# A change to a kernel

A Trainium2 kernel in raw Bass. Each change is traced through the code before it is run; then its result is given, and at the end why.

## The inputs

From the reference program:

~~~python
kernel_name = 'mk_macaron_d2_jaxref_r8_249a4c'
~~~

The reference program's inputs, by name, type and shape:

~~~text
L0_attn_x: float32 [2, 1024, 128]
L0_attn_W_qkv: float32 [384, 128]
L0_attn_W_out: float32 [128, 128]
L0_attn_b_out: float32 [128]
L0_ffn_Wqkv: float32 [6, 128, 3072]
L0_ffn_q_scale: float32 [6, 64]
L0_ffn_k_scale: float32 [6, 64]
L0_ffn_Wo: float32 [6, 1024, 128]
L0_ffn_ln_g: float32 [6, 128]
L0_ffn_ln_b: float32 [6, 128]
L0_ffn_W1: float32 [6, 128, 682]
L0_ffn_b1: float32 [6, 682]
L0_ffn_W2: float32 [6, 341, 128]
L0_ffn_b2: float32 [6, 128]
L1_attn_w_q: float32 [128, 128]
L1_attn_w_k: float32 [128, 128]
L1_attn_w_v: float32 [128, 128]
L1_attn_w_o: float32 [128, 128]
L1_attn_b_o: float32 [128]
L1_attn_ln_g: float32 [128]
L1_attn_ln_b: float32 [128]
L1_ffn_w_router: float32 [8, 128]
L1_ffn_w_fc: float32 [8, 64, 128]
L1_ffn_w_proj: float32 [8, 128, 64]
~~~

## The kernel

This version passes the check below. Parts that the changes do not touch are left out, as marked.

~~~python
from contextlib import ExitStack
import concourse.bass as bass
from concourse import mybir
ALU = mybir.AluOpType
ACT = mybir.ActivationFunctionType
AX = mybir.AxisListType
F32 = mybir.dt.float32
F32R = mybir.dt.float32r
BF16 = mybir.dt.bfloat16
I32 = mybir.dt.int32
P = 128
D = 128
HALF = D // 2
BATCH = 2
SEQ = 1024
TPB = SEQ // P
TILES = BATCH * TPB
DEPTH = 6
HEADS = 16
DH = 64
RH = DH // 2
WIN = 32
INNER = HEADS * DH
BLK = P // WIN
NWIN = 2 * WIN
DI = int(D * 4 * 2 / 3)
FC = [(0, P), (P, P), (2 * P, DI - 2 * P)]
LAST = DI - 2 * P
SLOTS = 20
NEG = -1e35
LN_EPS = 1e-5
LIN_EPS = 1e-6
PAIRS = HEADS // 2
NT = DEPTH * TILES
NG = NT // 4
NE = 8
EH = 64
H2 = 16
DK = D // H2
GQ = 4
NKB = SEQ // P
def slot(t):
    return t + 1 + (t >> 3)
STAGES = [("macaron", 0), ("linear", 0), ("macaron", 1), ("experts", 0), ("attention", 0), ("experts", 1)]
PARTS = dict(projected=4, squared=4, turned=4, v_projected=2, v_kept=2, qk_turned=4, qk_kept=4, added=2, summed=2,
             qk_rotated=2, p_turned=2, pT_kept=2, aT_kept=2, unit_gate=3, unit_up=3, gelu=3, gated=3)
FIRST_STEP, STEPS = -3, NT + 10
NEWTON = 11
MAGIC = 1597463007.0
class Counts:
    def __init__(self, macaron):
        self.macaron = macaron
    def part(self, n, name, i=0):
        return PARTS.get(name, 1) * (self.macaron * NT + n) + i + 1
    def group(self, g, name, i=0):
        return PARTS.get(name, 1) * (self.macaron * NG + g) + i + 1
    def step(self, s):
        return self.macaron * STEPS + s - FIRST_STEP + 1
    def mixed(self, s):
        return self.macaron * (NT + 7) + s - FIRST_STEP + 1
def build(nc, x_in, W, const, maskc, out):
    with ExitStack() as ctx:
        def sb(name, shape, dt=F32):
            return ctx.enter_context(nc.sbuf_tensor(name, shape, dt))
        sems = {}
        def sem(name):
            if name not in sems:
                sems[name] = ctx.enter_context(nc.semaphore(name))
            return sems[name]
        psum = ctx.enter_context(nc.psum_tensor("psum", [P, 8, 512], F32))
        bank = [psum[:, i, :] for i in range(8)]
        X = sb("X", [P, SLOTS, D])
        Y = sb("Y", [P, TILES, D])
        ident = sb("ident", [P, P])
        shift1 = sb("shift1", [P, P])
        lastrow = sb("lastrow", [P, P])
        rope = sb("rope", [P, 4, TPB, DH])
        ropes = sb("ropes", [P, 4, TPB, DH])
        identb = sb("identb", [P, P], BF16)
        mask = sb("mask", [P, 2, NWIN], BF16)
        half = sb("half", [P, 32])
        eps = sb("eps", [P, TILES])
        spare = sb("spare", [P, 1])
        wqkv = [sb(f"wqkv{i}", [P, 3 * INNER]) for i in range(2)]
        wo = [sb(f"wo{i}", [P, PAIRS, D]) for i in range(2)]
# ... lines 86 to 101 left out
        V = [sb(f"V{i}", [P, 2, PAIRS, DH]) for i in range(3)]
# ... lines 103 to 110 left out
        zs = sb("zs", [P, 2, HALF])
# ... lines 112 to 115 left out
        gT = sb("gT", [P, 3, 512])
        def flat(buf):
            names = "abcde"[0:len(buf.shape) - 1]
            return buf if len(names) == 1 else buf.rearrange("p %s -> p (%s)" % (" ".join(names), " ".join(names)))
        raw_w = flat(turn1[:, :, :, :, :]).rearrange("p (m d) -> p m d", d=P)
        raw_r = zn
        masks = flat(turn2[:, :, :, :, :])[:, 0:2 * NWIN]
        sel = flat(turn2[:, :, :, :, :])[0:NE, 1024:1024 + 4 * P].rearrange("p (a b) -> p a b", a=4)
        quarter = flat(turn2[:, :, :, :, :])[:, 256:256 + P]
        LOADS = 16 * 24
        stt = sb("stt", [P, TILES, 6])
        mva = sb("mva", [P, TILES + 2, 2])
        rstda = sb("rstda", [P, TILES])
        wT = sb("wT", [P, 16, P])
        wrT = sb("wrT", [P, NE])
        bias = sb("bias", [P, 4, D])
        kvT = sb("kvT", [P, D])
        mixk = sb("mixk", [P, D + 1])
        ones = sb("ones", [P, 1])
# ... lines 135 to 148 left out
        def finish_phase(eng, n):
            eng.drain().then_inc(phase, 1)
            eng.wait_ge(phase, 4 * n)
        def finish_phase_dve(dve, n):
            finish_phase(dve, n)
            dve.memset(spare[:, :], 0.0)
        first_phase, n = [], 2
        for kind, _ in STAGES:
            first_phase.append(n)
            n += 2
        END = n - 1
        macaron_at = [first_phase[i] for i, (kind, _) in enumerate(STAGES) if kind == "macaron"]
        def bc(ap, n):
            return ap.unsqueeze(2).broadcast_to([ap.shape[0], ap.shape[1], n])
        def sync_program(sp):
            ld = sem("const_loaded")
            sp.dma_start(ident[:, :], const[:, 0:128]).then_inc(ld, 16)
            sp.dma_start(shift1[:, :], const[:, 128:256]).then_inc(ld, 16)
            sp.dma_start(lastrow[:, :], const[:, 256:384]).then_inc(ld, 16)
            sp.dma_start(rope[:, :, :, :].rearrange("p a t d -> p (a t d)"),
                         const[:, 384:384 + 4 * TPB * DH]).then_inc(ld, 16)
            xv = x_in.rearrange("b (s p) f -> p (b s) f", p=P)
            sp.dma_start(X[:, 1:TPB + 1, :], xv[:, 0:TPB, :]).then_inc(ld, 16)
            sp.dma_start(X[:, TPB + 2:2 * TPB + 2, :], xv[:, TPB:, :]).then_inc(ld, 16)
            sp.dma_start(masks, maskc[:, 0:2 * NWIN]).then_inc(ld, 16)
            for i, (name, m) in enumerate((("L0_attn_W_qkv", 3), ("L0_attn_W_out", 1), ("L1_attn_w_q", 1),
                                           ("L1_attn_w_k", 1), ("L1_attn_w_v", 1), ("L1_attn_w_o", 1))):
                at = [0, 3, 4, 5, 6, 7][i]
                sp.dma_start(raw_w[:, at:at + m, :], W[name].rearrange("(m p) d -> p m d", p=P)).then_inc(ld, 16)
            sp.dma_start(raw_w[:, 8:12, :], W["L1_ffn_w_fc"].rearrange("(m e) h d -> (e h) m d", m=4)).then_inc(ld, 16)
            sp.dma_start(raw_w[:, 12:16, :].rearrange("p m (e h) -> p (m e) h", e=2),
                         W["L1_ffn_w_proj"].rearrange("e d h -> d e h")).then_inc(ld, 16)
            sp.dma_start(raw_r[0:NE, :], W["L1_ffn_w_router"]).then_inc(ld, 16)
            for i, name in enumerate(("L0_attn_b_out", "L1_attn_b_o", "L1_attn_ln_g", "L1_attn_ln_b")):
                sp.dma_start(bias[:, i, :], W[name].partition_broadcast(P)).then_inc(ld, 16)
            sp.dma_start(erank[:, :], maskc[:, 2 * NWIN:2 * NWIN + NE]).then_inc(ld, 16)
            sp.dma_start(stackc[:, :], maskc[:, 2 * NWIN + NE:2 * NWIN + NE + 4]).then_inc(ld, 16)
            sp.dma_start(sel[:, :, :].rearrange("p a b -> p (a b)"),
                         maskc[0:NE, 2 * NWIN + NE + 4:2 * NWIN + NE + 4 + 4 * P]).then_inc(ld, 16)
            sp.dma_start(quarter, const[:, 384 + 4 * TPB * DH:384 + 4 * TPB * DH + P]).then_inc(ld, 16)
            for layer in range(2 * DEPTH):
                if layer >= 2:
                    at = Counts((layer - 2) // DEPTH)
                    done = (layer - 2) % DEPTH * TILES + TILES - 1
                    sp.wait_ge(sem("attn_out"), at.part(done, "attn_out"))
                load_attention_weights(sp, layer)
                if layer >= 2:
                    sp.wait_ge(sem("unit_out"), at.group(done // 4, "unit_out"))
                load_unit_weights(sp, layer)
            sp.wait_ge(phase, 4 * END)
            ov = out.rearrange("b (s p) f -> p (b s) f", p=P)
            sp.dma_start(ov[:, 0:TPB, :], X[:, 1:TPB + 1, :]).then_inc(sem("stored"), 16)
            sp.dma_start(ov[:, TPB:, :], X[:, TPB + 2:2 * TPB + 2, :]).then_inc(sem("stored"), 16)
            sp.wait_ge(sem("stored"), 32)
        AW = 4
        def load_attention_weights(sp, layer):
            i, s, of = layer % 2, sem("attn_weights%d" % (layer % 2)), layer % DEPTH
            sp.dma_start(wqkv[i][:, :], W["Wqkv"][of, :, :]).then_inc(s, 16)
            sp.dma_start(wo[i][:, :, :], W["Wo"][of, :, :].rearrange("(c p) f -> p c f", p=P)).then_inc(s, 16)
            sp.dma_start(qks[:, i, 0, :], W["q_scale"][of, :].partition_broadcast(P)).then_inc(s, 16)
            sp.dma_start(qks[:, i, 1, :], W["k_scale"][of, :].partition_broadcast(P)).then_inc(s, 16)
        UW = 12
        def load_unit_weights(sp, layer):
            i, s, of = layer % 2, sem("unit_weights%d" % (layer % 2)), layer % DEPTH
            sp.dma_start(w1[i][:, :], W["W1"][of, :, :]).then_inc(s, 16)
            sp.dma_start(w2[i][:, 0:2, :], W["W2"][of, 0:2 * P, :].rearrange("(c p) f -> p c f", p=P)).then_inc(s, 16)
            sp.dma_start(w2[i][0:LAST, 2, :], W["W2"][of, 2 * P:DI, :]).then_inc(s, 16)
            sp.dma_start(w2[i][LAST:LAST + 1, 2, :], W["b2"][of:of + 1, :]).then_inc(s, 16)
            sp.dma_start(lng[:, i:i + 1], W["ln_g"][of, :].unsqueeze(1)).then_inc(s, 16)
            sp.dma_start(lnb[:, i:i + 1], W["ln_b"][of, :].unsqueeze(1)).then_inc(s, 16)
            for h in range(2):
                for j, (c0, m) in enumerate(FC):
                    sp.dma_start(b1[0:m, i, 3 * h + j:3 * h + j + 1],
                                 W["b1"][of, h * DI + c0:h * DI + c0 + m].unsqueeze(1)).then_inc(s, 16)
        S_BANK, PT_BANK = (0, 1), (0, 1)
        QK_BANK, V_BANK, GATE_BANK, UP_BANK = (2, 3, 4, 2), (3, 4), (2, 3, 4), (2, 3, 4)
        OUT_BANK, TURN_BANK, WO_BANK, MIX_BANK, UNIT_BANK = (5, 6), (7, 5, 6, 7), 5, 6, 7
        SHIFT_AT, ZN_AT = P, 2 * P
        def on(n):
            return 0 <= n < NT
        def starts_batch(n):
            return n % TPB == 0
        def gate_group(s):
            return (s - 8) // 4 if s % 4 == 0 and 0 <= (s - 8) // 4 < NG else None
        def up_group(s):
            return gate_group(s - 1)
        def out_group(s):
            return gate_group(s - 2)
        def two_blocks(block, back):
            rows, cols = list(block.ap)
            return bass.AP(block.tensor, block.offset, [rows, [back, 2], cols])
        def macaron_pe(pe, c):
# ... lines 241 to 243 left out
            def refill(b, *by):
                for name, count in emptied.get(b, []):
                    pe.wait_ge(sem(name), count)
                emptied[b] = by
            def project_qk(n, q):
                b = QK_BANK[q]
                refill(b, ("turned", part(n, "turned", q)))
                w, a = q // 2, q % 2
                w0 = INNER * w + RH * a
                pe.matmul(bank[b][:, :], xT[:, n // TPB % 2, bass.ts(n % TPB, P)],
                          wqkv[n // TILES % 2][:, INNER * w:INNER * w + INNER].rearrange(
                              "p (h a d) -> p h a d", a=2, d=RH)[:, :, a, :],
                          start=True, stop=True).then_inc(sem("projected"), 1)
            def project_v(n, i):
                b = V_BANK[i]
                refill(b, ("v_kept", part(n, "v_kept", i)))
                t0 = P * (n % TPB) + 64 * i
                wv = wqkv[n // TILES % 2][:, 2 * INNER:3 * INNER].rearrange("p (h e d) -> p h e d", e=2, d=DH)
                for e in range(2):
                    mm = pe.matmul(bank[b][DH * e:DH * e + DH, :], xT[:, n // TPB % 2, t0:t0 + 64], wv[:, :, e, :],
                                   start=True, stop=True, skip_group_check=True)
                mm.then_inc(sem("v_projected"), 1)
            def turn_qk(n, i):
                w = i // 2
                b = TURN_BANK[i]
                refill(b, ("qk_kept", part(n, "qk_kept", i)))
                pe.wait_ge(sem("qk_rotated"), part(n, "qk_rotated", w))
                for j in range(4):
                    p = 4 * (i % 2) + j
                    mm = pe.transpose(bank[b][:, P * j:P * j + P], qkr[:, w, P * p:P * p + P], ident[:, :])
                mm.then_inc(sem("qk_turned"), 1)
            def scores(n):
                if on(n - 1):
                    pe.wait_ge(sem("pT_kept"), part(n - 1, "pT_kept", 1))
                pe.wait_ge(sem("qk_kept"), part(n, "qk_kept", 3))
                for e in range(2):
# ... lines 280 to 298 left out
            def attend(n, half):
                for i in range(4):
                    for blk in range(-1, 4):
                        for x in range(2):
# ... lines 303 to 307 left out
                            for e in range(2):
# ... lines 309 to 312 left out
                                mm = pe.matmul(bank[OUT_BANK[x]][DH * e:DH * e + DH, P * i + q0:P * i + q1],
                                               v[r0:r0 + WIN, blk // 2 % 2, p, :], pT[r0:r0 + WIN, p, q0:q1],
                                               start=first, stop=half == 1, skip_group_check=True)
                mm.then_inc(sem("attended" if half else "half_attended"), 1)
            def turn_p(n, i):
                b = PT_BANK[i]
                if i == 0:
                    pe.wait_ge(sem("normalised"), part(n, "normalised"))
                for j in range(4):
                    p = 4 * i + j
                    mm = pe.transpose(bank[b][:, P * j:P * j + P], prob[:, P * p:P * p + P], ident[:, :])
                mm.then_inc(sem("p_turned"), 1)
            def project_out(n):
                refill(WO_BANK, ("attn_added", part(n, "attn_added")))
                pe.wait_ge(sem("aT_kept"), part(n, "aT_kept", 1))
                for p in range(PAIRS):
                    mm = pe.matmul(bank[WO_BANK][:, 0:D], aT[:, p, :], wo[n // TILES % 2][:, p, :], start=(p == 0),
                                   stop=(p == PAIRS - 1))
                mm.then_inc(sem("attn_out"), 1)
            def step(s):
                x, u, k, t, o, v, z = s + 3, s + 2, s + 1, s, s - 1, s - 2, s - 4
                if on(t):
                    scores(t)
                if on(u):
                    if u % TILES == 0:
                        layer = DEPTH * c + u // TILES
                        pe.wait_ge(sem("attn_weights%d" % (layer % 2)), 16 * AW * (layer // 2 + 1))
                    pe.wait_ge(sem("xT_kept"), part(u, "xT_kept"))
                    for q in range(3):
                        project_qk(u, q)
                if on(o):
                    pe.wait_ge(sem("pT_kept"), part(o, "pT_kept", 1))
                    pe.wait_ge(sem("v_kept"), part(o, "v_kept", 1))
                    for i in range(2):
# ... lines 347 to 357 left out
                    turn_qk(k, 1)
                    turn_qk(k, 2)
                    project_v(k, 1)
                    turn_qk(k, 3)
                if on(t):
                    turn_p(t, 0)
                    turn_p(t, 1)
                if on(o):
                    project_out(o)
                if on(x) or on(v) or on(z):
                    b = MIX_BANK
                    filled = []
                    if on(x):
                        filled.append(("xT_kept", part(x, "xT_kept")))
                    if on(v):
                        filled.append(("shift_kept", part(v, "shift_kept")))
                    if on(z):
                        filled.append(("xnT_kept", part(z, "xnT_kept")))
                    refill(b, *filled)
                    if on(x):
                        if x >= TILES:
                            pe.wait_ge(sem("unit_added"), at.group((x - TILES) // 4, "unit_added"))
                        mm = pe.transpose(bank[b][:, 0:P], Y[:, x % TILES, :], ident[:, :])
                    if on(v):
                        pe.wait_ge(sem("attn_added"), part(v, "attn_added"))
                        m0 = bank[b][:, SHIFT_AT:SHIFT_AT + HALF]
                        first = starts_batch(v)
                        mm = pe.matmul(m0, shift1[:, :], Y[:, v % TILES, HALF:D], start=True, stop=first)
                        if not first:
                            mm = pe.matmul(m0, lastrow[:, :], Y[:, v % TILES - 1, HALF:D], start=False, stop=True)
                    if on(z):
                        pe.wait_ge(sem("unit_normed"), part(z, "unit_normed"))
                        mm = pe.transpose(bank[b][:, ZN_AT:ZN_AT + P], zn[:, :], ident[:, :])
                    mm.then_inc(sem("mixed"), 1)
                g = gate_group(s)
                if g is not None:
                    layer = DEPTH * c + g // 4
                    if g % 4 == 0:
                        pe.wait_ge(sem("unit_weights%d" % (layer % 2)), 16 * UW * (layer // 2 + 1))
                    pe.wait_ge(sem("xnT_kept"), part(4 * g + 3, "xnT_kept"))
                    for i, (c0, m) in enumerate(FC):
                        refill(GATE_BANK[i], ("gelu", at.group(g, "gelu", i)))
                        pe.matmul(bank[GATE_BANK[i]][0:m, :], w1[layer % 2][:, DI + c0:DI + c0 + m], xnT[:, g % 2, :],
                                  start=True, stop=True).then_inc(sem("unit_gate"), 1)
                g = up_group(s)
                if g is not None:
                    layer = DEPTH * c + g // 4
                    for i, (c0, m) in enumerate(FC):
                        refill(UP_BANK[i], ("gated", at.group(g, "gated", i)))
                        pe.matmul(bank[UP_BANK[i]][0:m, :], w1[layer % 2][:, c0:c0 + m], xnT[:, g % 2, :],
                                  start=True, stop=True).then_inc(sem("unit_up"), 1)
                g = out_group(s)
                if g is not None:
                    layer = DEPTH * c + g // 4
                    refill(UNIT_BANK, ("unit_added", at.group(g, "unit_added")))
                    for i in range(3):
                        m = P if i < 2 else LAST + 1
                        pe.wait_ge(sem("gated"), at.group(g, "gated", i))
                        for q in range(4):
                            mm = pe.matmul(bank[UNIT_BANK][:, P * q:P * q + P], gT[0:m, i, P * q:P * q + P],
                                           w2[layer % 2][0:m, i, :], start=(i == 0 and q == 0), stop=(i == 2),
                                           skip_group_check=True)
                    mm.then_inc(sem("unit_out"), 1)
            for s in range(FIRST_STEP, FIRST_STEP + STEPS):
                step(s)
        def four(b):
            return bank[b][:, :].rearrange("p (a b) -> p a b", a=4)
        def macaron_act(act, c):
            at = Counts(c)
            part, mixed = at.part, at.mixed
            def square(n, q):
                act.wait_ge(sem("projected"), part(n, "projected", q))
                if q % 2 == 0 and on(n - 1):
                    act.wait_ge(sem("summed"), part(n - 1, "summed", q // 2))
                act.activation(sq[:, q // 2, q % 2, :, :], bank[QK_BANK[q]][:, :].rearrange("p (h d) -> p h d", d=RH),
                               ACT.Square).then_inc(sem("squared"), 1)
            def keep_qk(n, i):
                act.wait_ge(sem("qk_turned"), part(n, "qk_turned", i))
                if i == 0 and on(n - 1):
                    act.wait_ge(sem("scores"), part(n - 1, "scores"))
                h0 = 4 * (i % 2)
                dst = qT[:, h0:h0 + 4, :] if i < 2 else kT[:, n % 2, h0:h0 + 4, :]
                act.activation(dst, four(TURN_BANK[i]), ACT.Copy).then_inc(sem("qk_kept"), 1)
            def keep_v(n, i):
                act.wait_ge(sem("v_projected"), part(n, "v_projected", i))
                act.activation(V[n % 3][:, i, :, :], bank[V_BANK[i]][:, :].rearrange("p (h d) -> p h d", d=DH),
                               ACT.Copy).then_inc(sem("v_kept"), 1)
            def step(s):
                x, u, k, t, o, v, z = s + 3, s + 2, s + 1, s, s - 1, s - 2, s - 4
                if on(u):
                    square(u, 0)
                    square(u, 1)
                if on(t):
                    act.wait_ge(sem("centred"), part(t, "centred"))
                    act.activation(prob[:, :], prob[:, :], ACT.Exp).then_inc(sem("exp_done"), 1)
                if on(u):
                    square(u, 2)
                if on(k):
                    keep_qk(k, 0)
                if on(o):
                    act.wait_ge(sem("attended"), part(o, "attended"))
                    for i in range(2):
                        act.activation(aT[:, 4 * i:4 * i + 4, :], four(OUT_BANK[i]), ACT.Copy).then_inc(
                            sem("aT_kept"), 1)
                if on(u):
                    square(u, 3)
                if on(k):
                    keep_v(k, 0)
                    keep_qk(k, 1)
                    keep_qk(k, 2)
                    keep_v(k, 1)
                    keep_qk(k, 3)
                if on(t):
                    for i in range(2):
                        act.wait_ge(sem("p_turned"), part(t, "p_turned", i))
                        act.activation(pT[:, 4 * i:4 * i + 4, :], four(PT_BANK[i]), ACT.Copy).then_inc(
                            sem("pT_kept"), 1)
                if on(x) or on(v) or on(z):
                    act.wait_ge(sem("mixed"), mixed(s))
                if on(x):
                    c0 = P * (x % TPB)
                    act.activation(xT[0:HALF, x // TPB % 2, c0:c0 + P], bank[MIX_BANK][0:HALF, 0:P], ACT.Copy)
                    act.activation(xT[HALF:D, x // TPB % 2, c0 + 1:c0 + P + 1], bank[MIX_BANK][HALF:D, 0:P],
                                   ACT.Copy).then_inc(sem("xT_kept"), 1)
                if on(v):
                    if on(v - 2):
                        act.wait_ge(sem("unit_normed"), part(v - 2, "unit_normed"))
                    act.activation(zs[:, v % 2, :], bank[MIX_BANK][:, SHIFT_AT:SHIFT_AT + HALF], ACT.Copy).then_inc(
                        sem("shift_kept"), 1)
                if on(z):
                    lay = (DEPTH * c + z // TILES) % 2
                    if z % TILES == 0:
                        layer = DEPTH * c + z // TILES
                        act.wait_ge(sem("unit_weights%d" % (layer % 2)), 16 * UW * (layer // 2 + 1))
                    act.activation(xnT[:, z // 4 % 2, P * (z % 4):P * (z % 4) + P], bank[MIX_BANK][:, ZN_AT:ZN_AT + P],
                                   ACT.Identity, bias=lnb[:, lay:lay + 1], scale=lng[:, lay:lay + 1]).then_inc(
                        sem("xnT_kept"), 1)
                g = gate_group(s)
                if g is not None:
                    lay = (DEPTH * c + g // 4) % 2
                    for i, (c0, m) in enumerate(FC):
                        act.wait_ge(sem("unit_gate"), at.group(g, "unit_gate", i))
                        act.activation(gel[0:m, i, :], bank[GATE_BANK[i]][0:m, :], ACT.Gelu,
                                       bias=b1[0:m, lay, 3 + i:4 + i]).then_inc(sem("gelu"), 1)
            for s in range(FIRST_STEP, FIRST_STEP + STEPS):
                step(s)
        def macaron_dve(dve, c):
            at = Counts(c)
            part, mixed = at.part, at.mixed
            def scale_ropes(layer):
                dve.wait_ge(sem("attn_weights%d" % (layer % 2)), 16 * AW * (layer // 2 + 1))
                for w in range(2):
                    for tr in range(2):
                        for i in range(2):
                            o = ropes[:, 2 * w + tr, :, RH * i:RH * i + RH]
                            f = qks[:, layer % 2, w, RH * (i ^ tr):RH * (i ^ tr) + RH]
                            e = dve.tensor_tensor(o, rope[:, 2 * w + tr, :, RH * i:RH * i + RH],
                                                  f.unsqueeze(1).broadcast_to([P, TPB, RH]), ALU.mult)
                            e.then_inc(sem("ropes_scaled"), 1)
                dve.wait_ge(sem("ropes_scaled"), 8 * (layer + 1))
            def rotate(n, q):
                w, a = q // 2, q % 2
                dve.wait_ge(sem("squared"), part(n, "squared", q))
                if on(n - 1) and a == 0:
                    dve.wait_ge(sem("qk_rotated"), part(n - 1, "qk_rotated", w))
                src = bank[QK_BANK[q]][:, :].rearrange("p (h d) -> p h d", d=RH)
                for tr in range(2):
                    dst = (turn1[:, w, a, :, :], turn2[:, w, 1 - a, :, :])[tr]
                    i = a ^ tr
                    tab = ropes[:, 2 * w + tr, n % TPB, RH * i:RH * i + RH]
                    e = dve.tensor_tensor(dst, src, tab.unsqueeze(1).broadcast_to([P, HEADS, RH]), ALU.mult)
                e.then_inc(sem("turned"), 1)
            def lengths(n, w):
                dve.wait_ge(sem("squared"), part(n, "squared", 2 * w + 1))
                dve.tensor_reduce(ss[:, 16 * w:16 * w + 16], sq[:, w, :, :, :].rearrange("p a h d -> p h a d"),
                                  AX.XY, ALU.add).then_inc(sem("summed"), 1)
            def step(s):
# ... lines 535 to 537 left out
                if on(t):
                    dve.wait_ge(sem("scores"), part(t, "scores"))
                    both = psum[:, S_BANK[0]:S_BANK[0] + 2, :].rearrange("p a b -> p (a b)")
                    dve.tensor_reduce(nmax[:, :], both.rearrange("p (h k) -> p h k", k=NWIN), AX.X, ALU.max,
                                      negate=True).then_inc(sem("maxima"), 1)
                    dve.wait_ge(sem("maxima"), part(t, "maxima"))
                    if on(t - 1):
                        dve.wait_ge(sem("p_turned"), part(t - 1, "p_turned", 1))
                    dve.tensor_tensor(prob[:, :].rearrange("p (h e k) -> p e h k", e=2, k=NWIN),
                                      both.rearrange("p (e h k) -> p e h k", e=2, k=NWIN),
                                      nmax[:, :].rearrange("p (e h) -> p e h", e=2).unsqueeze(3).broadcast_to(
                                          [P, 2, PAIRS, NWIN]), ALU.add).then_inc(sem("centred"), 1)
                if on(z):
                    dve.wait_ge(sem("rnorm"), at.step(s - 1))
                    if on(z - 1):
                        dve.wait_ge(sem("mixed"), mixed(s - 1))
                    dve.tensor_scalar(zn[:, 0:HALF], Y[:, z % TILES, 0:HALF], mv[:, 0:1], rn[:, 32:33], ALU.subtract,
                                      ALU.mult)
                    dve.tensor_scalar(zn[:, HALF:D], zs[:, z % 2, :], mv[:, 0:1], rn[:, 32:33], ALU.subtract,
                                      ALU.mult).then_inc(sem("unit_normed"), 1)
                if on(v):
                    dve.wait_ge(sem("shift_kept"), part(v, "shift_kept"))
                    dve.bn_stats(st6[:, 0, :], Y[:, v % TILES, 0:HALF])
                    dve.bn_stats(st6[:, 1, :], zs[:, v % 2, :]).then_inc(sem("unit_stats"), 1)
                if on(u):
                    rotate(u, 0)
                if on(v):
                    dve.wait_ge(sem("unit_stats"), part(v, "unit_stats"))
                    if on(z):
                        dve.wait_ge(sem("unit_normed"), part(z, "unit_normed"))
                    dve.bn_aggr(mv[:, :], st6[:, :, :]).then_inc(sem("unit_moments"), 1)
                if on(t):
# ... lines 570 to 578 left out
                if s > FIRST_STEP:
                    dve.wait_ge(sem("rnorm"), at.step(s - 1))
                if on(v):
                    dve.wait_ge(sem("unit_moments"), part(v, "unit_moments"))
# ... lines 583 to 591 left out
                elif on(z):
                    dve.wait_ge(sem("unit_normed"), part(z, "unit_normed"))
                if on(u - 1):
                    dve.wait_ge(sem("qk_rotated"), part(u - 1, "qk_rotated", 1))
                dve.tensor_scalar(rn[:, :].bitcast(I32), ss[:, :].bitcast(I32), -0.5, MAGIC, ALU.mult,
                                  ALU.add).then_inc(sem("guessed"), 1)
                if on(o):
                    dve.wait_ge(sem("attn_out"), part(o, "attn_out"))
                    dve.tensor_tensor(Y[:, o % TILES, :], bank[WO_BANK][:, 0:D], Y[:, o % TILES, :],
                                      ALU.add).then_inc(sem("attn_added"), 1)
                g = up_group(s)
                if g is not None:
                    lay = (DEPTH * c + g // 4) % 2
                    for i, (c0, m) in enumerate(FC):
                        dve.wait_ge(sem("unit_up"), at.group(g, "unit_up", i))
                        dve.wait_ge(sem("gelu"), at.group(g, "gelu", i))
                        dve.scalar_tensor_tensor(gT[0:m, i, :], bank[UP_BANK[i]][0:m, :], b1[0:m, lay, i:i + 1],
                                                 gel[0:m, i, :], ALU.add, ALU.mult).then_inc(sem("gated"), 1)
                g = out_group(s)
                if g is not None:
                    dve.wait_ge(sem("unit_out"), at.group(g, "unit_out"))
                    y4 = Y[:, 4 * (g % 4):4 * (g % 4) + 4, :]
                    dve.tensor_tensor(y4, four(UNIT_BANK), y4, ALU.add).then_inc(sem("unit_added"), 1)
            for s in range(FIRST_STEP, FIRST_STEP + STEPS):
                step(s)
            dve.wait_ge(sem("unit_added"), at.group(NG - 1, "unit_added"))
        def macaron_pool(pool, c):
            at = Counts(c)
            part, mixed = at.part, at.mixed
            def scale(n, w):
                r = rn[:, 16 * w:16 * w + 16]
                pool.wait_ge(sem("added"), part(n, "added", w))
                if on(n - 1):
                    pool.wait_ge(sem("qk_turned"), part(n - 1, "qk_turned", 2 * w + 1))
                pool.tensor_tensor(qkr[:, w, :].rearrange("p (h a d) -> p a h d", a=2, d=RH), turn1[:, w, :, :, :],
                                   r.unsqueeze(1).unsqueeze(3).broadcast_to([P, 2, HEADS, RH]),
                                   ALU.mult).then_inc(sem("qk_rotated"), 1)
            def add(n, w):
                pool.wait_ge(sem("turned"), part(n, "turned", 2 * w + 1))
                t1 = turn1[:, w, :, :, :].rearrange("p a h d -> p (a h d)")
                pool.tensor_tensor(t1, t1, turn2[:, w, :, :, :].rearrange("p a h d -> p (a h d)"), ALU.add).then_inc(
                    sem("added"), 1)
            def rsqrt(s):
                n0 = NEWTON * (at.step(s) - 1)
                pool.wait_ge(sem("guessed"), at.step(s))
                for i in range(3):
                    if i:
# ... lines 639 to 647 left out
            def step(s):
                u, k, t = s + 2, s + 1, s
                if on(k):
                    pool.wait_ge(sem("rnorm"), at.step(s - 1))
                    scale(k, 0)
                    scale(k, 1)
                if on(t):
                    pool.wait_ge(sem("inverted"), part(t, "inverted"))
                    pv = prob[:, :].rearrange("p (h k) -> p h k", k=NWIN)
                    pool.tensor_tensor(pv, pv, bc(rden[:, :], NWIN), ALU.mult).then_inc(sem("normalised"), 1)
                if on(u):
                    add(u, 0)
                    add(u, 1)
                rsqrt(s)
            for s in range(FIRST_STEP, FIRST_STEP + STEPS):
                step(s)
        def stats_dve(dve, n):
            with dve.Fori(0, TILES) as t:
                dve.bn_stats(stt[:, bass.ds(t, 1), :].rearrange("p a b -> p (a b)"),
                             X[:, bass.ds(slot(t), 1), :].rearrange("p a b -> p (a b)")).then_inc(
                    sem("x_stats"), 1)
            dve.wait_ge(sem("x_stats"), TILES * n)
            for t in range(TILES):
                dve.bn_aggr(mva[:, t, :], stt[:, t, :]).then_inc(sem("x_moments"), 1)
        def stats_pool(pool, n):
            pool.wait_ge(sem("x_moments"), TILES * n)
            pool.tensor_tensor(rstda[:, :], mva[:, 0:TILES, 1], eps[:, :], ALU.add).then_inc(sem("x_var"), 1)
            pool.wait_ge(sem("x_var"), n)
            pool.tensor_tensor(rstda[:, :], rstda[:, :], half[:, 0:TILES], ALU.pow).then_inc(sem("x_rstd"), 1)
        def norm_dve(dve, n):
            dve.wait_ge(sem("x_rstd"), n)
            with dve.Fori(0, TILES) as t:
                dve.tensor_scalar(Y[:, bass.ds(t, 1), :].rearrange("p a b -> p (a b)"),
                                  X[:, bass.ds(slot(t), 1), :].rearrange("p a b -> p (a b)"),
                                  mva[:, bass.ds(t, 1), 0:1].rearrange("p a b -> p (a b)"),
                                  rstda[:, bass.ds(t, 1)], ALU.subtract, ALU.mult)
        def norm_tiles_dve(dve, out8, batch, done):
            for i in range(TPB):
                t = TPB * batch + i
                dve.tensor_scalar(out8[:, i, :], X[:, bass.ds((TPB + 1) * batch + 1 + i, 1), :].rearrange(
                    "p a f -> p (a f)"),
                    mva[:, bass.ds(t, 1), 0:1].rearrange("p a b -> p (a b)"), rstda[:, bass.ds(t, 1)],
                    ALU.subtract, ALU.mult).then_inc(sem(done), 1)
        stage8 = aT
        yT8 = qT
        def turn8_pe(pe, name, n8, n):
            for h in range(2):
                pe.wait_ge(sem(name + "_normed"), n8)
                for i in range(4):
                    mm = pe.transpose(bank[h][:, P * i:P * i + P], stage8[:, 4 * h + i, :], ident[:, :])
                mm.then_inc(sem(name + "_turned%d" % h), 1)
        def turn8_act(act, name, n):
            for h in range(2):
                act.wait_ge(sem(name + "_turned%d" % h), n)
                act.activation(yT8[:, 4 * h:4 * h + 4, :], bank[h][:, :].rearrange("p (a b) -> p a b", a=4),
                               ACT.Copy).then_inc(sem(name + "_yT%d" % h), 1)
        def flat8(buf):
            return buf[:, :, :].rearrange("p a b -> p (a b)")
# ... lines 706 to 740 left out
        def linear_act(act):
            with act.Fori(0, BATCH) as b:
                turn8_act(act, "lin", b + 1)
# ... lines 744 to 870 left out
        GROUPS, SECTIONS = BATCH * H2 // GQ, 2 * BATCH * H2 // GQ
        LEAD, KEPT = 20, 12
# ... lines 873 to 888 left out
        def section(i):
            return i // 8, i // 2 % 4, i % 2
        def proj_fill(j):
            if j < -LEAD:
                i = j + LEAD + 4
                return 0, i // 2, i % 2
            n, i = divmod(j + 38, 32)
            return (n, i // 2, i % 2) if 0 < n < GROUPS and i < 4 else None
        def stack_step(j):
            n, i = divmod(j + 34, 32)
            if 0 < n < GROUPS and i in (0, 2, 6, 8):
                return n, (0, 2, 6, 8).index(i)
            return None
        def max_section(j):
            n = (j + 3) // 16
            return n if (j + 3) % 16 == 0 and 0 <= n < SECTIONS else None
        def keep_section(j):
            n = (j - 18) // 16
            return n if (j - 18) % 16 == 0 and 0 <= n < SECTIONS else None
        def out_section(j):
            return keep_section(j - 2)
        def weighed(j):
            w = (j - 3) // 2
            return w if (j - 3) % 2 == 0 and 0 <= w < 8 * SECTIONS else None
        def exp_tiles(j):
            return (2 * j, 2 * j + 1) if 0 <= j < 16 * SECTIONS else ()
        def max_unit(j):
            return j + LEAD if 0 <= j + LEAD < 16 * SECTIONS else None
# ... lines 917 to 925 left out
            def refill(b, name, count):
                if b in emptied:
                    pe.wait_ge(sem(emptied[b][0]), emptied[b][1])
                emptied[b] = (name, count)
# ... lines 930 to 945 left out
            def project(n, w, h):
                b, g = n // 4, n % 4
                r = RING_OF["proj", (n, w, h)]
                refill(r, "at_raw", 4 * n + 2 * w + h + 1)
                pe.matmul(bank[r][:, :], at_w[:, 512 * w + P * g:512 * w + P * g + P],
                          at_yT[:, SEQ * b + 512 * h:SEQ * b + 512 * h + 512], start=True, stop=True).then_inc(
                    sem("at_proj"), 1)
            def scores2(u):
                n, t, r = u // 32, u // 4 % 8, u % 4
                if u % 32 == 0:
                    pe.wait_ge(sem("at_stacked"), 2 * n + 2)
                if u >= 2:
                    pe.wait_ge(sem("at_maxed"), u - 1)
                for h in range(2):
                    mm = pe.matmul(bank[S2_BANK[u % 2] + h][:, :], qst[n % 2][32 * r:32 * r + 32, P * t:P * t + P],
                                   kst[n % 2][32 * r:32 * r + 32, 512 * h:512 * h + 512], start=True, stop=True)
                mm.then_inc(sem("at_scores"), 1)
            def turn_max(i):
                r = RING_OF["max", i]
                refill(r, "at_m", i + 1)
                pe.wait_ge(sem("at_maxed"), 16 * i + 16)
                for j in range(4):
                    mm = pe.transpose(bank[r][:, P * j:P * j + P], at_max[:, i % 2, P * j:P * j + P], ident[:, :])
                mm.then_inc(sem("at_m_turned"), 1)
            def scores_by_key(v):
                i, kb, r = v // 32, v % 32 // 4, v % 4
                n, qh = i // 2, i % 2
                b = RING_OF["st", v]
                refill(b, "at_exp", v + 1)
                if v % 32 == 0:
                    pe.wait_ge(sem("at_m"), i + 1)
                pe.matmul(bank[b][:, :], kst[n % 2][32 * r:32 * r + 32, P * kb:P * kb + P],
                          qst[n % 2][32 * r:32 * r + 32, 512 * qh:512 * qh + 512], start=True, stop=False)
                pe.matmul(bank[b][:, :], onesr[32 * r:32 * r + 32, :], mrow[i % 2][32 * r:32 * r + 32, :],
                          start=False, stop=True).then_inc(sem("at_st"), 1)
            def weigh(w):
                i, kb = w // 8, w % 8
                b, g, _ = section(i)
                pe.wait_ge(sem("at_exp"), 4 * w + 4)
                if kb == 0:
                    pe.wait_ge(sem("at_o_kept"), i + 1)
                for r in range(GQ):
                    mm = pe.matmul(bank[O_BANK][32 * r:32 * r + DK + 1, :], at_v[:, NKB * b + kb, GQ * g + r, :],
                                   at_pT[(4 * w + r) % KEPT], start=(kb == 0), stop=(kb == NKB - 1),
                                   skip_group_check=True)
                mm.then_inc(sem("at_weighed"), 1)
            def turn_out(i):
                r = RING_OF["out", i]
                refill(r, "at_o", i + 1)
                pe.wait_ge(sem("at_o_kept"), i + 2)
                for j in range(4):
                    mm = pe.transpose(bank[r][:, P * j:P * j + P], at_oT[i % 2][:, P * j:P * j + P], ident[:, :])
                mm.then_inc(sem("at_o_turned"), 1)
# ... lines 999 to 1027 left out
            def keep_raw(n, w, h):
                act.wait_ge(sem("at_proj"), 4 * n + 2 * w + h + 1)
                if n and h == 0:
                    act.wait_ge(sem("at_stacked"), 2 * (n - 1) + w + 1)
                act.activation(at_raw[:, w, 512 * h:512 * h + 512], bank[RING_OF["proj", (n, w, h)]][:, :], ACT.Copy,
                               scale=(float(DK) ** -0.5, 1.0)[w]).then_inc(sem("at_raw"), 1)
# ... lines 1034 to 1075 left out
            def round_high(n, w):
                dve.wait_ge(sem("at_raw"), 4 * n + 2 * w + 2)
                if n:
                    dve.wait_ge(sem("at_stacked"), 2 * (n - 1) + w + 1)
                dve.tensor_copy(hi[w], at_raw[:, w, :]).then_inc(sem("at_high"), 1)
            def stack(n, w):
                dve.wait_ge(sem("at_parts"), 2 * (2 * n + w) + 2)
                if n >= 2 and w == 0:
                    dve.wait_ge(sem("at_exp"), 64 * (n - 1))
                    dve.wait_ge(sem("at_maxed"), 32 * (n - 1))
                dve.tensor_tensor((qst, kst)[w][n % 2][:, :], at_raw[:, w, :], at_low[w], ALU.add).then_inc(
                    sem("at_stacked"), 1)
# ... lines 1088 to 1149 left out
            def split(n, w):
                pool.wait_ge(sem("at_high"), 2 * n + w + 1)
                pool.tensor_scalar(at_low[w], hi[w].bitcast(F32), stackc[:, 2 * w + 1:2 * w + 2], 0.0, ALU.mult,
                                   ALU.add).then_inc(sem("at_parts"), 1)
                pool.tensor_scalar(at_raw[:, w, :], at_raw[:, w, :], stackc[:, 2 * w:2 * w + 1], 0.0, ALU.mult,
                                   ALU.add).then_inc(sem("at_parts"), 1)
# ... lines 1156 to 1164 left out
        def _(sp):
            sync_program(sp)
# ... lines 1167 to 1258 left out
_INS = ['L0_attn_x', 'L0_attn_W_qkv', 'L0_attn_W_out', 'L0_attn_b_out', 'L0_ffn_Wqkv', 'L0_ffn_q_scale',
# ... lines 1260 to 1298 left out
def kernel(**inputs):
# ... lines 1300 to 1309 left out
    for name, a in named.items():
        arrays[f"in_{name}_dram"] = a
        args[name] = nc.dram_tensor(f"in_{name}_dram", a.shape, _mybir.dt.from_np(a.dtype), kind="ExternalInput").ap()
    o = nc.dram_tensor("out_0_dram", (BATCH, SEQ, D), _mybir.dt.float32, kind="ExternalOutput").ap()
    W = {k.replace("L0_ffn_", ""): v for k, v in args.items() if k.startswith("L0_ffn_")}
# ... lines 1315 to 1319 left out
~~~

## The check

Each version is built for the chip and then run in the instruction-level simulator with its race detector on. The run must end, and the outputs must be finite and agree with the reference within bounds. A version can fail by a data race, a semaphore race, a deadlock, NaN or inf, wrong values, a read of memory that it has not written, or a refusal by the build. The simulator fills memory that was never written with NaN and refuses most reads of bytes that still belong to an earlier tile.

## Change 1, to the kernel above

~~~diff
--- before.py
+++ after.py
@@ -43,7 +43,7 @@
     return t + 1 + (t >> 3)
 STAGES = [("macaron", 0), ("linear", 0), ("macaron", 1), ("experts", 0), ("attention", 0), ("experts", 1)]
 PARTS = dict(projected=4, squared=4, turned=4, v_projected=2, v_kept=2, qk_turned=4, qk_kept=4, added=2, summed=2,
-             qk_rotated=2, p_turned=2, pT_kept=2, aT_kept=2, unit_gate=3, unit_up=3, gelu=3, gated=3)
+             qk_rotated=2, p_turned=2, pT_kept=2, aT_kept=2, unit_gate=3, unit_up=3, gelu=3, gated=3, shifted=32)
 FIRST_STEP, STEPS = -3, NT + 10
 NEWTON = 11
 MAGIC = 1597463007.0
@@ -72,8 +72,6 @@
         X = sb("X", [P, SLOTS, D])
         Y = sb("Y", [P, TILES, D])
         ident = sb("ident", [P, P])
-        shift1 = sb("shift1", [P, P])
-        lastrow = sb("lastrow", [P, P])
         rope = sb("rope", [P, 4, TPB, DH])
         ropes = sb("ropes", [P, 4, TPB, DH])
         identb = sb("identb", [P, P], BF16)
@@ -122,7 +120,7 @@
         masks = flat(turn2[:, :, :, :, :])[:, 0:2 * NWIN]
         sel = flat(turn2[:, :, :, :, :])[0:NE, 1024:1024 + 4 * P].rearrange("p (a b) -> p a b", a=4)
         quarter = flat(turn2[:, :, :, :, :])[:, 256:256 + P]
-        LOADS = 16 * 24
+        LOADS = 16 * 22
         stt = sb("stt", [P, TILES, 6])
         mva = sb("mva", [P, TILES + 2, 2])
         rstda = sb("rstda", [P, TILES])
@@ -163,8 +161,6 @@
         def sync_program(sp):
             ld = sem("const_loaded")
             sp.dma_start(ident[:, :], const[:, 0:128]).then_inc(ld, 16)
-            sp.dma_start(shift1[:, :], const[:, 128:256]).then_inc(ld, 16)
-            sp.dma_start(lastrow[:, :], const[:, 256:384]).then_inc(ld, 16)
             sp.dma_start(rope[:, :, :, :].rearrange("p a t d -> p (a t d)"),
                          const[:, 384:384 + 4 * TPB * DH]).then_inc(ld, 16)
             xv = x_in.rearrange("b (s p) f -> p (b s) f", p=P)
@@ -186,20 +182,34 @@
             sp.dma_start(sel[:, :, :].rearrange("p a b -> p (a b)"),
                          maskc[0:NE, 2 * NWIN + NE + 4:2 * NWIN + NE + 4 + 4 * P]).then_inc(ld, 16)
             sp.dma_start(quarter, const[:, 384 + 4 * TPB * DH:384 + 4 * TPB * DH + P]).then_inc(ld, 16)
-            for layer in range(2 * DEPTH):
-                if layer >= 2:
-                    at = Counts((layer - 2) // DEPTH)
-                    done = (layer - 2) % DEPTH * TILES + TILES - 1
-                    sp.wait_ge(sem("attn_out"), at.part(done, "attn_out"))
+            for layer in range(2):
                 load_attention_weights(sp, layer)
-                if layer >= 2:
-                    sp.wait_ge(sem("unit_out"), at.group(done // 4, "unit_out"))
                 load_unit_weights(sp, layer)
+            for c in range(2):
+                at = Counts(c)
+                for n in range(NT):
+                    shift_tile(sp, at, n)
+                    layer, tile = DEPTH * c + n // TILES, n % TILES
+                    if tile == TILES - 1 and layer < 2 * DEPTH - 2:
+                        load_attention_weights(sp, layer + 2)
+                    if tile == 8 and 1 <= layer <= 2 * DEPTH - 2:
+                        before = Counts((layer - 1) // DEPTH)
+                        sp.wait_ge(sem("unit_out"), before.group((layer - 1) % DEPTH * 4 + 3, "unit_out"))
+                        load_unit_weights(sp, layer + 1)
             sp.wait_ge(phase, 4 * END)
             ov = out.rearrange("b (s p) f -> p (b s) f", p=P)
             sp.dma_start(ov[:, 0:TPB, :], X[:, 1:TPB + 1, :]).then_inc(sem("stored"), 16)
             sp.dma_start(ov[:, TPB:, :], X[:, TPB + 2:2 * TPB + 2, :]).then_inc(sem("stored"), 16)
             sp.wait_ge(sem("stored"), 32)
+        def shift_tile(sp, at, n):
+            y, z = Y[:, n % TILES, HALF:D], zs[:, n % 2, :]
+            sp.wait_ge(sem("attn_added"), at.part(n, "attn_added"))
+            if n >= 2:
+                sp.wait_ge(sem("unit_normed"), at.part(n - 2, "unit_normed"))
+            sp.dma_start(z[1:P, :], y[0:P - 1, :]).then_inc(sem("shifted"), 16)
+            row = zero_row if n % TPB == 0 else Y[P - 1:P, n % TILES - 1, HALF:D]
+            sp.dma_start(z[0:1, :], row).then_inc(sem("shifted"), 16)
+        zero_row = const[1:2, 384 + 4 * TPB * DH:384 + 4 * TPB * DH + HALF]
         AW = 4
         def load_attention_weights(sp, layer):
             i, s, of = layer % 2, sem("attn_weights%d" % (layer % 2)), layer % DEPTH
@@ -223,7 +233,7 @@
         S_BANK, PT_BANK = (0, 1), (0, 1)
         QK_BANK, V_BANK, GATE_BANK, UP_BANK = (2, 3, 4, 2), (3, 4), (2, 3, 4), (2, 3, 4)
         OUT_BANK, TURN_BANK, WO_BANK, MIX_BANK, UNIT_BANK = (5, 6), (7, 5, 6, 7), 5, 6, 7
-        SHIFT_AT, ZN_AT = P, 2 * P
+        ZN_AT = P
         def on(n):
             return 0 <= n < NT
         def starts_batch(n):
@@ -364,13 +374,11 @@
                     turn_p(t, 1)
                 if on(o):
                     project_out(o)
-                if on(x) or on(v) or on(z):
+                if on(x) or on(z):
                     b = MIX_BANK
                     filled = []
                     if on(x):
                         filled.append(("xT_kept", part(x, "xT_kept")))
-                    if on(v):
-                        filled.append(("shift_kept", part(v, "shift_kept")))
                     if on(z):
                         filled.append(("xnT_kept", part(z, "xnT_kept")))
                     refill(b, *filled)
@@ -378,13 +386,6 @@
                         if x >= TILES:
                             pe.wait_ge(sem("unit_added"), at.group((x - TILES) // 4, "unit_added"))
                         mm = pe.transpose(bank[b][:, 0:P], Y[:, x % TILES, :], ident[:, :])
-                    if on(v):
-                        pe.wait_ge(sem("attn_added"), part(v, "attn_added"))
-                        m0 = bank[b][:, SHIFT_AT:SHIFT_AT + HALF]
-                        first = starts_batch(v)
-                        mm = pe.matmul(m0, shift1[:, :], Y[:, v % TILES, HALF:D], start=True, stop=first)
-                        if not first:
-                            mm = pe.matmul(m0, lastrow[:, :], Y[:, v % TILES - 1, HALF:D], start=False, stop=True)
                     if on(z):
                         pe.wait_ge(sem("unit_normed"), part(z, "unit_normed"))
                         mm = pe.transpose(bank[b][:, ZN_AT:ZN_AT + P], zn[:, :], ident[:, :])
@@ -472,18 +473,13 @@
                         act.wait_ge(sem("p_turned"), part(t, "p_turned", i))
                         act.activation(pT[:, 4 * i:4 * i + 4, :], four(PT_BANK[i]), ACT.Copy).then_inc(
                             sem("pT_kept"), 1)
-                if on(x) or on(v) or on(z):
+                if on(x) or on(z):
                     act.wait_ge(sem("mixed"), mixed(s))
                 if on(x):
                     c0 = P * (x % TPB)
                     act.activation(xT[0:HALF, x // TPB % 2, c0:c0 + P], bank[MIX_BANK][0:HALF, 0:P], ACT.Copy)
                     act.activation(xT[HALF:D, x // TPB % 2, c0 + 1:c0 + P + 1], bank[MIX_BANK][HALF:D, 0:P],
                                    ACT.Copy).then_inc(sem("xT_kept"), 1)
-                if on(v):
-                    if on(v - 2):
-                        act.wait_ge(sem("unit_normed"), part(v - 2, "unit_normed"))
-                    act.activation(zs[:, v % 2, :], bank[MIX_BANK][:, SHIFT_AT:SHIFT_AT + HALF], ACT.Copy).then_inc(
-                        sem("shift_kept"), 1)
                 if on(z):
                     lay = (DEPTH * c + z // TILES) % 2
                     if z % TILES == 0:
@@ -556,7 +552,7 @@
                     dve.tensor_scalar(zn[:, HALF:D], zs[:, z % 2, :], mv[:, 0:1], rn[:, 32:33], ALU.subtract,
                                       ALU.mult).then_inc(sem("unit_normed"), 1)
                 if on(v):
-                    dve.wait_ge(sem("shift_kept"), part(v, "shift_kept"))
+                    dve.wait_ge(sem("shifted"), part(v, "shifted", 31))
                     dve.bn_stats(st6[:, 0, :], Y[:, v % TILES, 0:HALF])
                     dve.bn_stats(st6[:, 1, :], zs[:, v % 2, :]).then_inc(sem("unit_stats"), 1)
                 if on(u):
~~~

### Trace

1. The hunks, in order.
 - `PARTS` gains `shifted=32`.
 - `shift1` and `lastrow` lose their SBUF tensors and their two loads; `LOADS` goes from 24 to 22 transfers.
 - `sync_program` loads weights for layers 0 and 1 first. It then walks `c` in 0..1 and `n` in 0..95, calling `shift_tile` and loading later weights inside that loop.
 - `shift_tile` and `zero_row` are new. Each tile gets two DMAs into `zs[:, n % 2, :]`, both on semaphore `shifted`.
 - `ZN_AT` becomes 128, inside bank 6.
 - PE loses the shift matmuls and the `shift_kept` entry of `refill`. ACT loses its copy to `zs`.
 - DVE waits on `shifted` in place of `shift_kept`.

2. Load count. Transfers on `const_loaded` after the edit: ident, rope, X twice, masks (5); six named weights (11); two `raw_w` blocks (13); router (14); four bias rows (18); erank, stackc, sel, quarter (22). This equals `16 * 22`. The old total with two more was 24, so the constant agrees.

3. Does `mixed(s)` still count right with `on(v)` dropped from the guard? NT = 6*16 = 96. `on(x)` holds for s = -3..92 and `on(z)` for s = 4..99. The union is -3..99, which is 103 = NT + 7 steps without a gap. `v` covered only 2..97, inside that range. PE increments once per such step and ACT uses the same guard, so the count is unchanged, and `mm` is always bound.

4. Value of the `shifted` wait. `part(v, "shifted", 31)` = 32*(96c + v) + 32. Tile 0 gives 32, tile 50 gives 1632, tile 95 of c=1 gives 6144. Each tile contributes 16 + 16, so a wait needs every increment of its own tile.

5. Could tile n+1's increments meet tile n's wait? The Trainium skill warns that two DMAs in flight on one semaphore can fill each other's count. `shift_tile(n+1)` waits for `attn_added` of n+1. DVE issues that add with o = n+1, so in step s = n+2. In that same step `on(v)` has v = n, and `dve.wait_ge(sem("shifted"), ...)` stands earlier than the `on(o)` block. Tile n+1's DMAs are thus issued only after DVE passed tile n's wait. From tile 95 to c=1 the chain is the same. The two DMAs of one tile are only ever awaited together, so the warning does not apply.

6. Deadlock through that chain? DVE in step s needs `shifted(s-2)`. SP needs `attn_added(s-2)`, issued in DVE step s-1, and `unit_normed(s-4)`, issued in step s in the `on(z)` block with z = s-4, above `on(v)`. First trip: tile 0, DVE step 2, `attn_added(0)` from step 1, no `unit_normed` wait. Last trip: tile 95, step 97, `unit_normed(93)` from step 97. No cycle forms.

7. Reuse of `zs`. Writing slot n%2 overwrites tile n-2, whose readers are `bn_stats` and the second `tensor_scalar`. The latter increments `unit_normed(n-2)`, which SP awaits, and DVE awaited `unit_stats(n-2)` before that. For c=1, n<2, `attn_added` of the second macaron comes after all of the first.

8. `Y` against the DMAs. Tile n reads `Y[n%16]` and the last row of `Y[n%16-1]`; both were written by awaited `attn_added` adds. Next writer: `unit_added` of group g in step 4g+10, on tiles 4g..4g+3. The last DMA reading those is tile 4g+4's row, awaited by DVE in step 4g+6. In flight at step 4g+10 are at most the DMAs of tiles 4g+8 and 4g+9, reading slots 4g+7 to 4g+9 modulo 16, disjoint from those four.

9. Weight reloads. Attention: layers 0..9 at tile 15 load layers 2..11, after `attn_added(n)`, which DVE issues behind `attn_out(n)`; PE's reads of `wqkv` and `wo` precede that. `qks` is read by `scale_ropes`, which waits `ropes_scaled`; where it is called is left out. Unit: layers L = 1..10 at tile 8 load layers 2..11 with parity (L-1)%2. The wait is on group 4(L-1)+3, with `Counts((L-1)//6)`; L=6 gives c=0, group 23. That `unit_out` falls in step 16L+6, before `attn_added(16L+8)` in step 16L+9, so SP does not stall. `unit_out` follows `gated`, which follows `gelu` and `xnT_kept`, covering b1, lng, lnb. Layer L+1 is first needed by ACT at z = 16(L+1), step 16L+20, in good time.

10. Bank 6 without the shift region. The x transpose fills columns 0:128 and zn fills 128:256, read back with the same `ZN_AT`. `refill` still covers both readers, `xT_kept` and `xnT_kept`. At s = 93..99 only z is on and its entry remains.

11. Legality and shape. `y[0:P-1, :]` to `z[1:P, :]` is 127x64 fp32 SBUF to SBUF; the row DMA is 1x64 on both sides. No cast, no PSUM operand, partitions only in dim 0. Row m receives `y[m-1]` and row 0 the previous tile's row 127, the shift named by the removed matrices.

12. Is `zero_row` zero? It is `const` row 1, first 64 columns of `quarter`. The filling lines (`shape_constants`) are left out. `quarter` sits beside quadrant-wise use such as `onesr[32 * r:32 * r + 32, :]`; a pattern with only each quadrant's first row set would make row 1 zero, but this stays unproved. Unseen uses of `shift1`, `lastrow` or `shift_kept` cannot be checked either.

13. Orders lost with the removed waits. PE's `attn_added(v)` wait guarded its shift read of Y, now gone; WO bank keeps its own `attn_added` refill. ACT's `unit_normed(v-2)` wait guarded `zs`, now SP's wait. `bn_stats` on `Y[v]` is ordered after the add through `shifted`.

14. Weighing: no printed line gives a fault. The riskiest access is the DMA write to `zs` sharing one semaphore across tiles, closed by DVE's `shifted` wait standing before `attn_added` in the same step. The residual risk is the unseen content of `quarter`, which would show as wrong values. A pass is expected.

Verdict before the run: it passes the check (chance of passing: 83 in 100).

### Result

The version failed with a semaphore race.

~~~text
SemaphoreRace: DVE (I-56187) waits for semaphore $107 shifted >= 32, which can be met by SP (I-107) (incremented it to 16), SP (I-108) (incremented it to 32) and also by SP (I-110) (incremented it to 48), SP (I-111) (incremented it to 64): on hardware the wait may pass after either.
~~~

## Trying a fix

DVE's wait for `shifted` >= 32 is tile 0's. SP's I-107 and I-108 are that tile's two DMAs; I-110 and I-111, up to 64, are tile 1's. Tile 1's issue only waits for `attn_added` 2, and nothing in `shift_tile` waits for tile 0's transfers. DVE's `v` is likely `s - 3` (its assignment is left out): the single `mv` and `rn[:, 32:33]` filled for `v` are used for `z` one step later, and `z` is likely `s - 4`. Tile 0's wait then stands in step 3, after `attn_added(1)` in step 2, so the shared semaphore in the new `dma_start` lines is the fault. A repair can order tile n+1's increments after tile n's. One SP wait at the end of `shift_tile` does so for every tile, including across macarons, with the counts unchanged.

~~~diff
--- before.py
+++ after.py
@@ -210,4 +210,5 @@
             row = zero_row if n % TPB == 0 else Y[P - 1:P, n % TILES - 1, HALF:D]
             sp.dma_start(z[0:1, :], row).then_inc(sem("shifted"), 16)
+            sp.wait_ge(sem("shifted"), at.part(n, "shifted", 31))
         zero_row = const[1:2, 384 + 4 * TPB * DH:384 + 4 * TPB * DH + HALF]
         AW = 4
~~~

Both increments of tile n are counted before SP issues tile n+1, so later increments are ordered after the counted ones and the DVE wait is sound. The new wait depends only on DMAs already issued, so it adds no cycle. With DVE one step later, `zs` and `Y` reuse still holds: tile 4g+4 is awaited in step 4g+7, before `unit_added` in 4g+10. The main risk is the unseen row behind `zero_row`, which could give wrong values. Chance of passing: 82 in 100.

The patched version passed the check.

The run confirms that the added `wait_ge` ends the race, and that `zero_row` and the other hunks together give right values; no chip ran it, and no hunk was tested alone. The offset `s - 3` is inferred from printed uses, and the patch does not rest on it. It cures the fault but gives up overlap: SP issues neither the next tile's DMAs nor later weight loads until both transfers land. The same wait could stand ahead of the next tile's first `dma_start`.

## Why change 1 failed

For a wait for at least a count, an increment that the wait did not count is safe if it is ordered after the wait or after the increments that the wait counted; the next tile's were ordered after neither. The Trainium skill's DMA page says that partial completions of a later DMA can fill an earlier one's count. Before the change `shift_kept` was raised by ACT alone, one copy after another in its queue.

The result on a chip can be wrong (not run): by the page's rule 127 partitions likely give k = 1 on HWDGE, so 15 of the 16 increments of each 127-row DMA come at once. Tile 1's 15 can then stand in for the one that tile 0 still lacks, and `bn_stats` may read stale `zs`.

The trace in hindsight. Step 5 failed: "In that same step `on(v)` has v = n". It took v = s-2 from the PE and ACT `step` and applied it to DVE without testing it. The printed `mixed(s - 1)` for `z - 1` matches PE's z = s-4, and the `rnorm` wait at `at.step(s - 1)` with the lone `mv` puts v one tile ahead of z. So the skill's warning about a shared semaphore, which step 5 dismissed, applies.

Step 6 should have DVE step s needing `shifted(s-3)`, and with it `attn_added(s-3)` from step s-2 and `unit_normed(s-5)` from step s-1; its first and last trips are in steps 3 and 98, and there is still no cycle. In step 8, tile 4g+4's wait is in step 4g+7, still before `unit_added` in step 4g+10, so its conclusion stands. Step 14 rests on step 5 and falls with it. So does the end of step 4, "so a wait needs every increment of its own tile": tile n+1's increments can stand in for missing ones of tile n.

To carry over. When a copy moves to DMAs that share one completion semaphore across tiles, derive the consumer engine's own pipeline offset from its buffers and waits, and check that the next tile's DMA is issued either after the consumer's wait for the current tile or after some wait for the current tile's DMAs; one of the two is enough.
